# Chain of four attention layers over two image pairs

A Trainium2 kernel in raw Bass, and a series of changes to it. Each change is traced through the code, then its result is given.

The kernel takes four images as two pairs and runs three attention layers per pair through `score` and `mix`, with `turn` between them in layers 0 and 2, then a group-normalised eight-head layer split into `UNITS` = 8 units. For each unit, `stack` gathers queries and keys, `score3` and `maxima_of` find row maxima, `max_rows` and `add_max_rows` fold them into the queries, `score_t` and `exps_t` form the exponentials, and `mix3` weights the values. The tensor engine writes PSUM, the scalar and vector engines read it, GpSimd splits the maxima into high and low parts, and the sync queue moves most of the data. SBUF buffers rotate by unit, for example `QKS[u % 4]`, `QSA[u % 2]` and `E3[u % 3]`. Each engine runs its own list of calls, and every dependency between engines is an explicit wait on a semaphore's running count.

## The inputs

The reference program's inputs, by name, type and shape:

~~~text
x: float32 [4, 64, 16, 16]
L0_conv_Wq: float32 [32, 64]
L0_conv_bq: float32 [32]
L0_conv_Wk: float32 [32, 64]
L0_conv_bk: float32 [32]
L0_conv_Wv: float32 [64, 64]
L0_conv_bv: float32 [64]
L1_conv_Wf: float32 [8, 64]
L1_conv_bf: float32 [8]
L1_conv_Wg: float32 [8, 64]
L1_conv_bg: float32 [8]
L1_conv_Wh: float32 [64, 64]
L1_conv_bh: float32 [64]
L1_conv_gamma: float32 [1]
L2_conv_Wq: float32 [64, 64]
L2_conv_Wk: float32 [64, 64]
L2_conv_Wv: float32 [64, 64]
L2_conv_gamma: float32 [1]
L3_conv_gn_w: float32 [64]
L3_conv_gn_b: float32 [64]
L3_conv_qkv_w: float32 [192, 64]
L3_conv_qkv_b: float32 [192]
L3_conv_proj_w: float32 [64, 64]
L3_conv_proj_b: float32 [64]
L3_conv_gproj_w: float32 [64, 64]
L3_conv_gproj_b: float32 [64]
~~~

## The kernel

This version passes the check below. Parts that the changes do not touch are left out, as marked.

~~~python
from contextlib import ExitStack
import numpy as np
import concourse.bass as bass
from concourse import mybir
B, C, N = 4, 64, 256
PAIRS = 2
P = 128
HALF = N // 2
HID0 = 32
HID1 = 8
HEADS, HD = 8, 8
GROUP = 2
KINDS3 = 3
Q_LOW = (2, 3)
K_LOW = (1, 3)
QUAD = 32
MAXROW = KINDS3 * HD
HPG = P // QUAD
EPS = 1e-5
VALUES0 = 4
GROUPS = [
    [("w0", P), ("cols", 16)],
# ... lines 23 to 27 left out
COLS = ["b0", "b1", "bv0", "gamma1", "gamma2", "bq3", "bk3", "ones_rows",
        "gn_w", "gn_b", "proj_b", "gproj_b", "minus_ones_rows", "bv3"]
def places():
    at, where, spans = 0, {}, []
    for group in GROUPS:
        first = at
        for name, width in group:
            where[name] = (at, width)
            at += width
        spans.append((first, at))
    return where, spans, at
def conv_attention_chain(nc: bass.Bass, x: bass.AP, pack: bass.AP, out: bass.AP):
    f32, f32r = mybir.dt.float32, mybir.dt.float32r
    ALU, ACT, AX = mybir.AluOpType, mybir.ActivationFunctionType, mybir.AxisListType
# ... lines 42 to 44 left out
    R = range(PAIRS)
    UNITS = 4 * PAIRS
    with ExitStack() as ctx:
        def sb(name, shape, dt=f32):
            return ctx.enter_context(nc.sbuf_tensor(name, shape, dt))
        def pair_sb(name, shape, dt=f32):
            return [sb(f"{name}{p}", shape, dt) for p in R]
        def pair_sem(name):
            return [ctx.enter_context(nc.semaphore(f"{name}{p}")) for p in R]
        W = sb("W", [P, width])
        def w(name):
            a, n = where[name]
            return W[:, a:a + n]
        def col(name):
            a = where["cols"][0] + COLS.index(name)
            return W[:, a:a + 1]
# ... lines 61 to 65 left out
        X = pair_sb("X", [P, N])
# ... lines 67 to 69 left out
        V = pair_sb("V", [P, 2, P])
        VS = pair_sb("VS", [P, 2, P])
        NM = [[sb(f"NM{p}{b}", [P, 2]) for b in range(2)] for p in R]
        SUM = pair_sb("SUM", [P, 2, 2])
        RS = pair_sb("RS", [P, 2, 2])
        RB = pair_sb("RB", [P, N])
        ATT = pair_sb("ATT", [P, N])
        E = [[sb(f"E{p}{b}", [P, 2, N]) for b in range(2)] for p in R]
        ET = [[sb(f"ET{p}{b}", [P, 2, N]) for b in range(2)] for p in R]
        ST6 = pair_sb("ST6", [P, 6])
        MV = pair_sb("MV", [P, 2])
        GM = pair_sb("GM", [P, 9])
        half_pow = sb("half_pow", [P, 1])
        XN = pair_sb("XN", [P, N])
        QH, QL = pair_sb("QH", [P, N], f32r), pair_sb("QL", [P, N], f32r)
        KH, KL = pair_sb("KH", [P, N], f32r), pair_sb("KL", [P, N], f32r)
        sel = {k: sb(f"sel_{k}", [P, 2, HEADS, QUAD], f32r) for k in ("qh", "ql", "kh", "kl")}
        QKS = [sb(f"QKS{i}", [P, 2, N], f32r) for i in range(4)]
        QSA = [sb(f"QSA{i}", [P, N], f32r) for i in range(2)]
        NM3 = [sb(f"NM3{i}", [P, 2, HPG]) for i in range(2)]
        AUGW = [sb(f"AUGW{i}", [P, 2, P], f32r) for i in range(2)]
        E3 = [sb(f"E3{i}", [P, HPG, 2, N]) for i in range(3)]
        VA = pair_sb("VA", [P, 2, 2, HEADS, QUAD])
        OS = [sb(f"OS{i}", [P, 2, N]) for i in range(2)]
        R3 = [sb(f"R3{i}", [P, 4, HPG]) for i in range(2)]
        ON = pair_sb("ON", [P, 2, 2, C])
        OT = pair_sb("OT", [P, N])
        Y = pair_sb("Y", [P, N])
        PS = [ctx.enter_context(nc.psum_tensor(f"PS{p}", [P, 2048], f32)) for p in R]
# ... lines 99 to 113 left out
        w_loaded = [ctx.enter_context(nc.semaphore(f"w_loaded{g}")) for g in range(len(GROUPS))]
        prep_vector = ctx.enter_context(nc.semaphore("prep_vector"))
        ones_set = ctx.enter_context(nc.semaphore("ones_set"))
        idle_set = ctx.enter_context(nc.semaphore("idle_set"))
        prep_pool = ctx.enter_context(nc.semaphore("prep_pool"))
        q_made, k_made, v_made = pair_sem("q_made"), pair_sem("k_made"), pair_sem("v_made")
        q_out, k_out, v_out = pair_sem("q_out"), pair_sem("k_out"), pair_sem("v_out")
        a2_made = ctx.enter_context(nc.semaphore("a2_made"))
        a2_out = ctx.enter_context(nc.semaphore("a2_out"))
# ... lines 123 to 137 left out
        stacked, stack_out, scores3, maxima3, max_high, max_parts = (
            ctx.enter_context(nc.semaphore(n)) for n in
            ("stacked", "stack_out", "scores3", "maxima3", "max_high", "max_parts"))
        aug_made, aug_out, scores_t, exps3, mixed3 = (
            ctx.enter_context(nc.semaphore(n)) for n in
            ("aug_made", "aug_out", "scores_t", "exps3", "mixed3"))
        o_out, o_out_v, turned3, recips3, on_out = (
            ctx.enter_context(nc.semaphore(n))
            for n in ("o_out", "o_out_v", "turned3", "recips3", "on_out"))
        second_norm = ctx.enter_context(nc.semaphore("second_norm"))
        out_bias_made = ctx.enter_context(nc.semaphore("out_bias_made"))
        back_made, ot_out, proj_made = (
            ctx.enter_context(nc.semaphore(n)) for n in ("back_made", "ot_out", "proj_made"))
        y_out, stored = pair_sem("y_out"), pair_sem("stored")
        def rows_of_maxima(u):
            return AUGW[u % 2][:, :, :].rearrange("q h (j r) -> q h j r", r=QUAD)
        def t_of(u, two):
            return t_late if two == 1 and u >= 6 else t_banks
        def mix_of(u):
            if u == 6:
                return bank_b[0][:, 0:N]
            if u == 7:
                return bank_a[1][:, 0:N]
            return mix_bank[:, 0:N]
        def score_bank(two):
            return (s_low, s_high)[two]
        block = ctx.enter_context(nc.Block())
        @block.sync
        def _(sp):
            for p in R:
                sp.dma_start(X[p][:, :], x_pairs[p]).then_inc(x_loaded[p], 16)
            for g, (a, z) in enumerate(spans):
                if g not in (0, VALUES0):
                    sp.dma_start(W[:, a:z], pack[:, a:z]).then_inc(w_loaded[g], 16)
            for p in R:
                sp.wait_ge(y_out[p], 1)
                sp.dma_start(out_pairs[p], Y[p][:, :]).then_inc(stored[p], 16)
            for p in R:
                sp.wait_ge(stored[p], 16)
        ZEROED = 2 * PAIRS + len(sel) + 1
        PREPARED = ZEROED + PAIRS + 1 + 2 * KINDS3
        @block.gpsimd
        def _(pool):
# ... lines 181 to 199 left out
            def group_rstd(p):
                pool.wait_ge(stat[p], (5, 6)[p])
                pool.tensor_tensor(GM[p][:, 3:4], GM[p][:, 2:3], half_pow[:, :], ALU.pow)\
                    .then_inc(rstd[p], 1)
            def parts_of_maxima(u):
                rows, maxima_u = rows_of_maxima(u), NM3[u % 2][:, :, :]
                pool.wait_ge(maxima3, 2 * u + 2)
                if u >= 2:
                    pool.wait_ge(aug_made, u - 1)
                pool.tensor_copy(rows[:, :, :, MAXROW], maxima_u).then_inc(max_high, 1)
                pool.wait_ge(max_high, u + 1)
                pool.tensor_tensor(rows[:, :, :, MAXROW + 1], maxima_u,
                                   rows[:, :, :, MAXROW].bitcast(f32), ALU.subtract)\
                    .then_inc(max_parts, 1)
            def second_factors():
                m = GM[1]
                pool.wait_ge(rstd[1], 1)
                pool.tensor_tensor(m[:, 4:5], m[:, 3:4], col("gn_w"), ALU.mult)\
                    .then_inc(second_norm, 1)
                pool.wait_ge(second_norm, 1)
                pool.tensor_scalar(m[:, 5:6], m[:, 8:9], m[:, 4:5], col("gn_b"), ALU.mult,
                                   ALU.subtract).then_inc(second_norm, 1)
            def second_normalised():
                m = GM[1]
                pool.wait_ge(second_norm, 2)
                pool.tensor_scalar(m[:, 6:7], MV[1][:, 0:1], m[:, 4:5], m[:, 5:6], ALU.mult,
                                   ALU.subtract).then_inc(second_norm, 1)
                pool.tensor_scalar(XN[1][:, :], X[1][:, :], m[:, 4:5], m[:, 5:6], ALU.mult,
                                   ALU.subtract).then_inc(xn_out[1], 1)
            group_rstd(0)
            group_rstd(1)
            second_factors()
            parts_of_maxima(0)
            second_normalised()
            for u in range(1, UNITS):
                parts_of_maxima(u)
        @block.tensor
        def _(pe):
            def keep_clock(n, bank):
                for _ in range(n):
                    pe.matmul(bank[:, 0:N], idle[:, 0:P], idle[:, :], start=True, stop=True)
            def idle_rows():
                for r, bank in ((2, bank_d[0]), (3, bank_d[1])):
                    rows = slice(r * QUAD, (r + 1) * QUAD)
                    pe.matmul(bank[:, 0:N], idle[rows, 0:P].bitcast(f32),
                              idle[rows, :].bitcast(f32), start=True, stop=True)
            def halves(t, rows, half):
                return t[rows, half * HALF:(half + 1) * HALF]
            def values(layer, tokens, p):
                if layer == 0:
                    pe.wait_ge(w_loaded[VALUES0], 16)
                bank = v3_bank if layer == 3 else bank_c[p][:, 0:N]
                if layer == 3 and p == 1:
                    pe.wait_ge(stat[1], 8)
                for half in range(2):
                    mm = pe.matmul(bank[:, half * P:(half + 1) * P],
                                   tokens[:, half * HALF:(half + 1) * HALF], w(f"wv{layer}"),
                                   start=True, stop=True)
                mm.then_inc(v_made[p], 1)
            def values1(p):
                if p == 0:
                    pe.wait_ge(ones_set, 1)
                for half in range(2):
                    to = bank_c[p][:, N + half * P:N + (half + 1) * P]
                    pe.matmul(to, one_rows[:, :], w("vb1"), start=True, stop=False)
                    mm = pe.matmul(to, X[p][:, half * HALF:(half + 1) * HALF], w("wv1"),
                                   start=False, stop=True)
                mm.then_inc(v_made[p], 1)
            def spread_reciprocals(layer, p):
                pe.wait_ge(recips[p], layer + 1)
                if layer == 0 and p == 1:
                    pe.wait_ge(rows_out[0], 1)
                elif layer == 2:
                    pe.wait_ge(rows_out[1 - p], 1 + p)
                for half in range(2):
                    at = p * N + half * HALF
                    for b in range(2):
                        mm = pe.matmul(bank_d[1][b * C:(b + 1) * C, at:at + HALF],
                                       RS[p][:, b, half:half + 1].broadcast_to([P, C]),
                                       ident, start=True, stop=True)
                mm.then_inc(rows_made[p], 1)
            def project(layer, p):
                if layer == 0:
                    pe.wait_ge(x_loaded[p], 16)
                    if p == 0:
                        pe.wait_ge(w_loaded[0], 16)
                else:
                    if p == 0:
                        pe.wait_ge(w_loaded[layer], 16)
                    pe.wait_ge(x_new[p], layer)
                if layer == 2 and p == 0:
                    pe.wait_ge(a2_out, 1)
                lhs = A2[:, :] if layer == 2 else w(f"w{layer}")
                pe.matmul(bank_a[p][:, 0:N], lhs, X[p][:, :], start=True, stop=True)\
                    .then_inc(q_made[p], 1)
            def query_key_product():
                pe.wait_ge(w_loaded[2], 16)
                pe.matmul(bank_d[0][:, 0:P], w("nq2"), w("nk2"), start=True, stop=True)\
                    .then_inc(a2_made, 1)
            def out_bias_product():
                pe.wait_ge(w_loaded[3], 16)
                pe.matmul(bank_d[0][:, P:P + 1], w("wp3"), col("bv3"), start=True,
                          stop=True).then_inc(out_bias_made, 1)
            def score(layer, p):
                pe.wait_ge(q_out[p], layer + 1)
                if layer < 2:
                    pe.wait_ge(k_out[p], layer + 1)
                lhs = Qs[p]
                rhs = X[p] if layer == 2 else K0s[p]
                size = C if layer == 2 else QUAD
                for half in range(2):
                    for b in range(2):
                        rows = slice(b * size, (b + 1) * size)
                        bank = (bank_a, bank_b)[b][p]
                        mm = pe.matmul(bank[:, half * N:(half + 1) * N], halves(lhs, rows, half),
                                       rhs[rows, :], start=True, stop=True)
                        if half == 1:
                            mm.then_inc(scores[p], 1)
                    if layer == 0:
                        idle_rows()
            def turn(layer, b, p):
                bank = (bank_a, bank_b)[b][p]
                pe.wait_ge(exps[p], 2 * layer + b + 1)
                if layer == 0 and p == 0 and b == 0:
                    pe.wait_ge(w_loaded[1], 16)
                for m in range(2):
                    for n in range(2):
                        tp = pe.transpose(bank[:, m * N + n * HALF:m * N + (n + 1) * HALF],
                                          E[p][b][:, n, m * HALF:(m + 1) * HALF], ident)
                tp.then_inc(turned[p], 1)
            def mix(layer, p):
                pe.wait_ge(v_out[p], layer + 1)
                if layer != 1:
                    pe.wait_ge(turned_out[p], layer // 2 + 1)
                    pe.wait_ge(turned_out1[p], layer // 2 + 1)
                lhs, rhs = (VS[p], E[p]) if layer == 1 else (V[p], ET[p])
                for m in range(2):
                    for b in range(2):
# ... lines 338 to 341 left out
            def group_means(p):
                pe.wait_ge(stat[p], 2)
                if p == 1:
                    pe.wait_ge(v_out[0], 4)
                pe.matmul(mean_banks[p][:, 0:2], w("gavg"), MV[p][:, :], start=True, stop=True)\
                    .then_inc(group_mean[p], 1)
            def project3(p):
                if p == 0:
                    pe.wait_ge(w_loaded[3], 16)
                    pe.wait_ge(stat[0], 8)
                else:
                    pe.wait_ge(second_norm, 3)
                pe.matmul(mean_banks[p][:, 0:1], w("wg3"), GM[p][:, 6:7], start=True, stop=True)\
                    .then_inc(gfeat_made[p], 1)
                if p == 1:
                    return
                pe.wait_ge(xn_out[p], 1)
                pe.matmul(k3_banks[p], w("wk3"), XN[p][:, :], start=True, stop=True)\
                    .then_inc(k_made[p], 1)
                pe.matmul(q3_banks[p], w("wq3"), XN[p][:, :], start=True, stop=True)\
                    .then_inc(q_made[p], 1)
            def stack(u):
                p, b, g = u // 4, u // 2 % 2, u % 2
                if u == 0:
                    pe.wait_ge(prep_pool, PREPARED)
                else:
                    pe.wait_ge(stack_out, u)
                if u == 4:
                    pe.wait_ge(q_low[1], 1)
                for i, side, hi, lo, high, low in ((1, "k", KH, KL, k_high, k_low),
                                                   (0, "q", QH, QL, q_high, q_low)):
                    if u % 4 == 0:
                        pe.wait_ge(high[p], 1)
                        pe.wait_ge(low[p], 1)
                    for part, t in (("h", hi), ("l", lo)):
                        lhs = sel[side + part][:, b, g * HPG:(g + 1) * HPG, :]
                        mm = pe.matmul(stack_bank[:, i * N:(i + 1) * N],
                                       lhs.rearrange("c h r -> c (h r)"), t[p][:, :],
                                       start=(part == "h"), stop=(part == "l"))
                mm.then_inc(stacked, 1)
            def score3(u, two):
                pe.wait_ge(stack_out, u + 1)
                if u > 0:
                    pe.wait_ge(maxima3, 2 * u - 1 + two)
                elif two == 1:
                    pe.wait_ge(x_new[1], 3)
                bank = score_bank(two)
                for half in range(2):
                    for j in (2 * two, 2 * two + 1):
                        rows = slice(j * QUAD, j * QUAD + MAXROW)
                        at = (j % 2) * 2 * N + half * N
                        mm = pe.matmul(bank[:, at:at + N],
                                       QKS[u % 4][rows, 0, half * HALF:(half + 1) * HALF],
                                       QKS[u % 4][rows, 1, :], start=True, stop=True)
                mm.then_inc(scores3, 1)
            def max_rows(u):
                pe.wait_ge(max_parts, u + 1)
                if u == 1:
                    pe.wait_ge(stat[1], 8)
                elif u == 2:
                    pe.wait_ge(o_out, 1)
                elif u > 2:
                    pe.wait_ge(o_out, u - 2)
                for half in range(2):
                    mm = pe.matmul(row_bank[:, half * HALF:(half + 1) * HALF],
                                   AUGW[u % 2][:, half, :], ident_r[:, :], start=True, stop=True)
                mm.then_inc(aug_made, 1)
            def score_t(u, two):
                pe.wait_ge(aug_out, u + 1)
                if u == 0 and two == 0:
                    pe.wait_ge(turned_out[1], 2)
                    pe.wait_ge(turned_out1[1], 2)
                elif u == 6 and two == 1:
                    pe.wait_ge(maxima3, 2 * UNITS)
                elif u == 7:
                    pe.wait_ge(exps3, 13 + two)
                else:
                    pe.wait_ge(exps3, 2 * u + two)
                for m in range(2):
                    for j in (2 * two, 2 * two + 1):
                        rows = slice(j * QUAD, (j + 1) * QUAD)
                        at = (j % 2) * 2 * N + m * N
                        mm = pe.matmul(t_of(u, two)[:, at:at + N],
                                       QKS[u % 4][rows, 1, m * HALF:(m + 1) * HALF],
                                       QSA[u % 2][rows, :], start=True, stop=True)
                mm.then_inc(scores_t, 1)
            def mix3(u):
                p, b, g = u // 4, u // 2 % 2, u % 2
                pe.wait_ge(exps3, 2 * u + 2)
                pe.wait_ge(v_out[p], 4)
                if u < 6:
                    pe.wait_ge(aug_out, u + (3 if u else 2))
                if u == 0:
                    pe.wait_ge(v_out[1], 4)
                elif u < 6:
                    pe.wait_ge(o_out, u)
                if u == 6:
                    pe.wait_ge(maxima3, 2 * UNITS - 1)
                for m in range(2):
                    for j in range(HPG):
                        mm = pe.matmul(mix_of(u)[j * QUAD:(j + 1) * QUAD, :],
                                       VA[p][:, m, b, g * HPG + j, :], E3[u % 3][:, j, m, :],
                                       start=(m == 0), stop=(m == 1))
                mm.then_inc(mixed3, 1)
            def turn3(batch, groups, n):
                if n != 4:
                    pe.wait_ge(o_out, (2, 4, 5, 0, 6)[n - 1])
                if n in (3, 4):
                    pe.wait_ge(o_out_v, n - 2)
                if n in (3, 5):
                    pe.wait_ge(on_out, n - 1)
                if n == 1:
                    pe.wait_ge(stack_out, UNITS)
                if n == 2:
                    pe.wait_ge(maxima3, 2 * UNITS - 1)
                if n == 4:
                    pe.wait_ge(exps3, 15)
                bank = (stack_bank, turn_bank, turn_bank, turn_late)[batch]
                for g in groups:
                    for half in range(2):
                        at = (2 * g + half) * P
                        tp = pe.transpose(bank[:, at:at + P],
                                          OS[batch % 2][:, g, half * HALF:(half + 1) * HALF], ident)
                tp.then_inc(turned3, 1)
            def back3(p):
                pe.wait_ge(on_out, (2, 5)[p])
                bank = (stack_bank, back_late)[p]
                if p == 1:
                    pe.wait_ge(exps3, 2 * UNITS)
                for half in range(2):
                    tp = pe.transpose(bank[:, half * HALF:(half + 1) * HALF],
                                      ON[p][:, half, :, :].rearrange("q b c -> q (b c)"), ident)
                tp.then_inc(back_made, 1)
            def out3(p):
                pe.wait_ge(ot_out, p + 1)
                bank = (stack_bank, back_late)[p]
                pe.matmul(bank[:, 0:N], w("wp3"), OT[p][:, :], start=True, stop=True)\
                    .then_inc(proj_made, 1)
            def project_second():
                pe.wait_ge(stack_out, 4)
                pe.wait_ge(xn_out[1], 1)
                pe.matmul(k3_banks[1], w("wk3"), XN[1][:, :], start=True, stop=True)\
                    .then_inc(k_made[1], 1)
                pe.matmul(q3_banks[1], w("wq3"), XN[1][:, :], start=True, stop=True)\
                    .then_inc(q_made[1], 1)
            pe.wait_ge(idle_set, 1)
            keep_clock(9, bank_d[0])
            project(0, 0)
            project(0, 1)
            keep_clock(1, bank_d[0])
            score(0, 0)
            score(0, 1)
            values(0, X[0], 0)
            values(0, X[1], 1)
            keep_clock(3, bank_d[0])
            turn(0, 0, 0)
            turn(0, 1, 0)
            spread_reciprocals(0, 0)
            mix(0, 0)
            query_key_product()
            turn(0, 0, 1)
            project(1, 0)
            turn(0, 1, 1)
            spread_reciprocals(0, 1)
            score(1, 0)
            mix(0, 1)
            values1(0)
# ... lines 509 to 522 left out
            mix(2, 0)
            keep_clock(4, bank_b[0])
            turn(2, 0, 1)
            values(2, X[1], 1)
            group_means(0)
            turn(2, 1, 1)
            spread_reciprocals(2, 1)
            keep_clock(6, bank_b[0])
            project3(0)
            mix(2, 1)
            stack(0)
            values(3, XN[0], 0)
            score3(0, 0)
            score3(0, 1)
            stack(1)
            group_means(1)
            keep_clock(4, bank_b[1])
            score3(1, 0)
            stack(2)
            keep_clock(4, bank_b[1])
            score3(1, 1)
            keep_clock(2, bank_b[1])
            max_rows(0)
            stack(3)
            score_t(0, 0)
            score3(2, 0)
            project3(1)
            project_second()
            score_t(0, 1)
            max_rows(1)
            score3(2, 1)
            values(3, XN[1], 1)
            score_t(1, 0)
            score3(3, 0)
            mix3(0)
            score_t(1, 1)
            score3(3, 1)
            max_rows(2)
            stack(4)
            score_t(2, 0)
            score3(4, 0)
            stack(5)
            max_rows(3)
            score_t(2, 1)
            score3(4, 1)
            mix3(1)
            score_t(3, 0)
            score3(5, 0)
            stack(6)
            max_rows(4)
            score_t(3, 1)
            score3(5, 1)
            mix3(2)
            score_t(4, 0)
            score3(6, 0)
            stack(7)
            max_rows(5)
            score_t(4, 1)
            score3(6, 1)
            mix3(3)
            score_t(5, 0)
            score3(7, 0)
            turn3(0, (0, 1), 1)
            max_rows(6)
            score_t(5, 1)
            score3(7, 1)
            mix3(4)
            score_t(6, 0)
            score_t(6, 1)
            max_rows(7)
            turn3(1, (0, 1), 2)
            score_t(7, 0)
            mix3(5)
            score_t(7, 1)
            mix3(6)
            turn3(2, (0, 1), 3)
            mix3(7)
            turn3(3, (0,), 4)
            back3(0)
            pe.wait_ge(exps3, 2 * UNITS)
            turn3(3, (1,), 5)
            out3(0)
            keep_clock(2, spare_late)
            back3(1)
            keep_clock(3, spare_late)
            out3(1)
        @block.scalar
        def _(act):
            def queries(layer, p):
                if layer == 0 and p == 0:
                    act.wait_ge(w_loaded[0], 16)
                act.wait_ge(q_made[p], layer + 1)
                if layer < 2:
                    rows = slice(0, 2 * HID0)
                    act.activation(Qs[p][rows, :], bank_a[p][rows, 0:N], ACT.Identity,
                                   bias=col(f"b{layer}")[rows, :]).then_inc(q_out[p], 1)
                else:
                    act.activation(Qs[p][:, :], bank_a[p][:, 0:N], ACT.Copy).then_inc(q_out[p], 1)
            def product_out():
                act.wait_ge(a2_made, 1)
                act.activation(A2[:, :], bank_d[0][:, 0:P], ACT.Copy).then_inc(a2_out, 1)
            def values_copy(layer, p):
                act.wait_ge(v_made[p], layer + 1)
                act.activation(V[p][:, :, :].rearrange("t h c -> t (h c)"), bank_c[p][:, 0:N],
                               ACT.Copy).then_inc(v_out[p], 1)
            def exponents(layer, b, p):
                bank = (bank_a, bank_b)[b][p]
                act.wait_ge(maxima[p], 2 * layer + b + 1)
                for half in range(2):
                    e = act.activation(E[p][b][:, half, :], bank[:, half * N:(half + 1) * N],
                                       ACT.Exp, bias=NM[p][b][:, half:half + 1],
                                       accum_out=SUM[p][:, b, half:half + 1])
                e.then_inc(exps[p], 1)
            def reciprocals_copy(layer, p):
                act.wait_ge(rows_made[p], layer // 2 + 1)
                act.activation(RB[p][:, :], bank_d[1][:, p * N:(p + 1) * N], ACT.Copy)\
                    .then_inc(rows_out[p], 1)
            def turned_copy(layer, p):
                act.wait_ge(turned[p], 2 * (layer // 2) + 1)
                act.activation(ET[p][0][:, :, :].rearrange("m h n -> m (h n)"), bank_a[p][:, :],
                               ACT.Copy).then_inc(turned_out[p], 1)
            def high_parts(p):
                act.wait_ge(k_made[p], 1)
                act.wait_ge(stat[p], (9, 7)[p])
                if p == 1:
                    act.wait_ge(q_made[1], 4)
                act.activation(KH[p][:, :], k3_banks[p], ACT.Identity, bias=GM[p][:, 2:3])\
                    .then_inc(k_high[p], 1)
                act.wait_ge(q_made[p], 4)
                act.activation(QH[p][:, :], q3_banks[p], ACT.Identity, bias=col("bq3"))\
                    .then_inc(q_high[p], 1)
            def values3(p):
                act.wait_ge(v_made[p], 4)
                if p == 0:
                    act.wait_ge(prep_pool, PREPARED)
                else:
                    act.wait_ge(aug_out, 2)
                act.activation(VA[p].rearrange("t h b e r -> t (h b) e r")[:, :, :, 0:HD],
                               v3_bank.rearrange("t (x e d) -> t x e d", e=HEADS, d=HD),
                               ACT.Copy).then_inc(v_out[p], 1)
            def stack_copy(u):
                act.wait_ge(stacked, u + 1)
                if u >= 4:
                    act.wait_ge(scores_t, 2 * u - 6)
                act.activation(QKS[u % 4][:, :, :].rearrange("r i n -> r (i n)"), stack_bank[:, :],
                               ACT.Identity, bias=col("ones_rows")).then_inc(stack_out, 1)
            def exps_t(u, two):
                act.wait_ge(scores_t, 2 * u + two + 1)
                if u >= 3:
                    act.wait_ge(mixed3, u - 2)
                act.activation(
                    E3[u % 3][:, 2 * two:2 * two + 2, :, :].rearrange("k j m q -> k (j m q)"),
                    t_of(u, two)[:, :], ACT.Exp, scale=float(HD) ** -0.5).then_inc(exps3, 1)
            def o_copy(u):
                act.wait_ge(mixed3, u + 1)
                if u >= 4:
                    act.wait_ge(turned3, u // 2 - 1)
                act.activation(OS[u // 2 % 2][:, u % 2, :], mix_of(u), ACT.Copy).then_inc(o_out, 1)
            def ot_copy(p):
                act.wait_ge(back_made, p + 1)
                act.activation(OT[p][:, :], (stack_bank, back_late)[p][:, 0:N], ACT.Copy)\
                    .then_inc(ot_out, 1)
# ... lines 685 to 718 left out
            reciprocals_copy(2, 1)
            high_parts(0)
            stack_copy(0)
            values3(0)
            stack_copy(1)
            stack_copy(2)
            stack_copy(3)
            exps_t(0, 0)
            high_parts(1)
            exps_t(0, 1)
            values3(1)
            exps_t(1, 0)
            o_copy(0)
            exps_t(1, 1)
            stack_copy(4)
            exps_t(2, 0)
            stack_copy(5)
            exps_t(2, 1)
            o_copy(1)
            exps_t(3, 0)
            stack_copy(6)
            exps_t(3, 1)
            o_copy(2)
            exps_t(4, 0)
            stack_copy(7)
            exps_t(4, 1)
            o_copy(3)
            exps_t(5, 0)
            exps_t(5, 1)
            o_copy(4)
            exps_t(6, 0)
            exps_t(6, 1)
            exps_t(7, 0)
            exps_t(7, 1)
            o_copy(7)
            ot_copy(0)
            ot_copy(1)
        @block.vector
        def _(dve):
            dve.memset(idle[:, :].bitcast(f32), 0.0).then_inc(idle_set, 1)
            dve.wait_ge(w_loaded[0], 16)
            for i, name in enumerate(("bk3", "proj_b")):
                dve.scalar_tensor_tensor(feature_bias[:, i:i + 1], col("gproj_b"), 0.1, col(name),
                                         ALU.mult, ALU.add).then_inc(prep_vector, 1)
            def keys(layer, p):
                rows = slice(2 * HID0, 4 * HID0)
                dve.wait_ge(q_made[p], layer + 1)
                dve.tensor_scalar(K0s[p][:, :], bank_a[p][rows, 0:N], col(f"b{layer}")[rows, :],
                                  None, ALU.add).then_inc(k_out[p], 1)
            def row_maxima(layer, b, p):
                bank = (bank_a, bank_b)[b][p]
                dve.wait_ge(scores[p], 2 * layer + b + 1)
                dve.tensor_reduce(NM[p][b][:, :], bank.rearrange("r (h c) -> r h c", h=2), AX.X,
                                  ALU.max, negate=True).then_inc(maxima[p], 1)
            def reciprocals(layer, p):
                dve.wait_ge(exps[p], 2 * layer + 2)
                dve.reciprocal(RS[p][:, :, :], SUM[p][:, :, :]).then_inc(recips[p], 1)
            def scale_values(p):
                dve.wait_ge(v_made[p], 2)
                dve.wait_ge(recips[p], 2)
                dve.tensor_tensor(
                    VS[p].rearrange("t h (b c) -> t h b c", b=2),
                    bank_c[p][:, N:2 * N].rearrange("t (h b c) -> t h b c", h=2, b=2),
                    RS[p].rearrange("t b h -> t h b").unsqueeze(3).broadcast_to([P, 2, 2, C]),
                    ALU.mult).then_inc(v_out[p], 1)
            def turned_copy(layer, p):
                dve.wait_ge(turned[p], 2 * (layer // 2) + 2)
                dve.tensor_copy(ET[p][1][:, :, :].rearrange("m h n -> m (h n)"), bank_b[p][:, :])\
                    .then_inc(turned_out1[p], 1)
# ... lines 788 to 801 left out
            def small(p, n, ins):
                ins.then_inc(stat[p], 1)
                dve.wait_ge(stat[p], n)
            def statistics(p):
                dve.wait_ge(x_new[p], 3)
                small(p, 1, dve.bn_stats(ST6[p][:, :], X[p][:, :]))
                small(p, 2, dve.bn_aggr(MV[p][:, :], ST6[p][:, :]))
            def group_variance(p):
                m = GM[p]
                dve.wait_ge(group_mean[p], 1)
                if p == 1:
                    dve.tensor_copy(m[:, 8:9], mean_banks[1][:, 0:1]).then_inc(stat[1], 1)
                dve.tensor_tensor(m[:, 0:1], MV[p][:, 0:1], mean_banks[p][:, 0:1], ALU.subtract)\
                    .then_inc(stat[p], 1)
                small(p, 4 + p, dve.tensor_scalar(m[:, 7:8], mean_banks[p][:, 1:2], EPS, None,
                                                  ALU.add))
                small(p, 5 + p, dve.scalar_tensor_tensor(m[:, 2:3], m[:, 0:1], m[:, 0:1], m[:, 7:8],
                                                     ALU.mult, ALU.add))
            def normalise():
                p, m = 0, GM[0]
                dve.wait_ge(rstd[p], 1)
                small(p, 6, dve.tensor_tensor(m[:, 4:5], m[:, 3:4], col("gn_w"), ALU.mult))
                small(p, 7, dve.scalar_tensor_tensor(m[:, 5:6], mean_banks[p][:, 0:1], m[:, 4:5],
                                                     col("gn_b"), ALU.mult, ALU.subtract))
                dve.scalar_tensor_tensor(m[:, 6:7], MV[p][:, 0:1], m[:, 4:5], m[:, 5:6],
                                         ALU.mult, ALU.subtract).then_inc(stat[p], 1)
                dve.tensor_scalar(XN[p][:, :], X[p][:, :], m[:, 4:5], m[:, 5:6], ALU.mult,
                                  ALU.subtract).then_inc(xn_out[p], 1)
            def out_bias():
                dve.wait_ge(out_bias_made, 1)
                dve.wait_ge(prep_vector, 2)
                dve.tensor_tensor(feature_bias[:, 1:2], bank_d[0][:, P:P + 1],
                                  feature_bias[:, 1:2], ALU.add).then_inc(prep_vector, 1)
            def global_feature(p):
                m = GM[p]
                dve.wait_ge(gfeat_made[p], 1)
                if p == 0:
                    dve.wait_ge(prep_vector, 3)
                for column, i in ((2, 0), (1, 1)):
                    dve.scalar_tensor_tensor(m[:, column:column + 1], mean_banks[p][:, 0:1], 0.1,
                                             feature_bias[:, i:i + 1], ALU.mult, ALU.add)\
                        .then_inc(stat[p], 1)
            def low_queries(p):
                dve.wait_ge(q_high[p], 1)
                dve.scalar_tensor_tensor(QL[p][:, :], q3_banks[p], col("bq3"),
                                         QH[p][:, :].bitcast(f32), ALU.add, ALU.subtract)\
                    .then_inc(q_low[p], 1)
            def low_keys(p):
                dve.wait_ge(k_high[p], 1)
                if p == 1:
                    dve.wait_ge(q_high[1], 1)
                dve.scalar_tensor_tensor(KL[p][:, :], k3_banks[p], GM[p][:, 2:3],
                                         KH[p][:, :].bitcast(f32), ALU.add, ALU.subtract)\
                    .then_inc(k_low[p], 1)
            def maxima_of(u, two):
                dve.wait_ge(scores3, 2 * u + two + 1)
                if u >= 2:
                    dve.wait_ge(max_parts, u - 1)
                to = NM3[u % 2][:, :, 2 * two:2 * two + 2].rearrange("q h j -> q j h")
                dve.tensor_reduce(to, score_bank(two).rearrange("q (j h k) -> q j h k", j=2, h=2),
                                  AX.X, ALU.max, negate=True).then_inc(maxima3, 1)
            def add_max_rows(u):
                dve.wait_ge(aug_made, u + 1)
                if u == 1:
                    dve.wait_ge(v_made[1], 4)
                if u >= 2:
                    dve.wait_ge(scores_t, 2 * u - 2)
                dve.scalar_tensor_tensor(QSA[u % 2][:, :], row_bank, col("minus_ones_rows"),
                                         QKS[u % 4][:, 0, :].bitcast(f32), ALU.add, ALU.add)\
                    .then_inc(aug_out, 1)
            def o_copy_v(u):
                dve.wait_ge(mixed3, u + 1)
                dve.wait_ge(turned3, u // 2 - 1)
                dve.tensor_copy(OS[u // 2 % 2][:, u % 2, :], mix_of(u)).then_inc(o_out_v, 1)
# ... lines 876 to 891 left out
            def result(p):
                dve.wait_ge(proj_made, p + 1)
                dve.scalar_tensor_tensor(Y[p][:, :], (stack_bank, back_late)[p][:, 0:N],
                                         GM[p][:, 1:2], X[p][:, :], ALU.add, ALU.add)\
                    .then_inc(y_out[p], 1)
# ... lines 897 to 934 left out
            low_keys(0)
            low_queries(0)
            residual(2, 1)
            statistics(1)
            maxima_of(0, 0)
            group_variance(1)
            maxima_of(0, 1)
            maxima_of(1, 0)
            add_max_rows(0)
            maxima_of(1, 1)
            global_feature(1)
            maxima_of(2, 0)
            add_max_rows(1)
            maxima_of(2, 1)
            low_keys(1)
            low_queries(1)
            maxima_of(3, 0)
            add_max_rows(2)
            maxima_of(3, 1)
            maxima_of(4, 0)
            add_max_rows(3)
            maxima_of(4, 1)
            maxima_of(5, 0)
            add_max_rows(4)
            maxima_of(5, 1)
            maxima_of(6, 0)
            add_max_rows(5)
            maxima_of(6, 1)
            maxima_of(7, 0)
            add_max_rows(6)
            maxima_of(7, 1)
            divide3(0, (0, 1), 1)
            add_max_rows(7)
# ... lines 968 to 975 left out
def packed(i):
    where, _, width = places()
    pack = np.zeros((P, width), np.float32)
    def put(name, t):
        a, n = where[name]
        pack[:t.shape[0], a:a + t.shape[1]] = t
    def both(name, wt):
        a, _ = where[name]
        for b in range(2):
            pack[b * C:(b + 1) * C, a + b * C:a + b * C + wt.shape[1]] = wt
    def column(name, v):
        pack[:, where["cols"][0] + COLS.index(name)] = v
# ... lines 988 to 1007 left out
    pack[0:1, where["vb1"][0]:where["vb1"][0] + P] = np.tile(i["L1_conv_bh"], 2)
    column("b0", np.concatenate([np.tile(i["L0_conv_bq"], 2), np.tile(i["L0_conv_bk"], 2)]))
# ... lines 1010 to 1013 left out
    column("bv0", np.tile(i["L0_conv_bv"], 2))
    column("gamma1", i["L1_conv_gamma"][0])
    column("gamma2", i["L2_conv_gamma"][0])
    column("bq3", np.tile(qkv_b[0:C], 2))
    column("bk3", np.tile(qkv_b[C:2 * C], 2))
    column("bv3", np.tile(qkv_b[2 * C:], 2))
    for name, v in (("gn_w", i["L3_conv_gn_w"]), ("gn_b", i["L3_conv_gn_b"]),
                    ("proj_b", i["L3_conv_proj_b"]), ("gproj_b", i["L3_conv_gproj_b"])):
        column(name, np.tile(v, 2))
# ... lines 1023 to 1029 left out
def kernel(**inputs):
    import concourse.bacc as bacc
    from concourse.bass_utils import run_bass_kernel_spmd
    inputs = {k: np.asarray(v) for k, v in inputs.items()}
    arrays = {"x": np.ascontiguousarray(inputs["x"]), "pack": packed(inputs)}
    nc = bacc.Bacc("TRN2", target_bir_lowering=False, num_devices=1)
    args = [nc.dram_tensor(n, a.shape, mybir.dt.from_np(a.dtype), kind="ExternalInput").ap()
            for n, a in arrays.items()]
    args.append(nc.dram_tensor("out", (B, C, 16, 16), mybir.dt.float32, kind="ExternalOutput").ap())
    conv_attention_chain(nc, *args)
    return run_bass_kernel_spmd(nc, [arrays], core_ids=[0]).results[0]["out"]
~~~

## The check

Each version is built for the chip and then run in the instruction-level simulator with its race detector on. The run must end, and the outputs must be finite and agree with the reference within bounds. A version can fail by a data race (a PSUM bank conflict among them), a semaphore race, a deadlock, NaN or inf, wrong values, a read of memory that it has not written, or a refusal by the build. The simulator fills memory that was never written with NaN and refuses most reads of bytes that still belong to an earlier tile.

## Change 1, to the kernel above

~~~diff
--- before.py
+++ after.py
@@ -238,11 +238,6 @@
             def keep_clock(n, bank):
                 for _ in range(n):
                     pe.matmul(bank[:, 0:N], idle[:, 0:P], idle[:, :], start=True, stop=True)
-            def idle_rows():
-                for r, bank in ((2, bank_d[0]), (3, bank_d[1])):
-                    rows = slice(r * QUAD, (r + 1) * QUAD)
-                    pe.matmul(bank[:, 0:N], idle[rows, 0:P].bitcast(f32),
-                              idle[rows, :].bitcast(f32), start=True, stop=True)
             def halves(t, rows, half):
                 return t[rows, half * HALF:(half + 1) * HALF]
             def values(layer, tokens, p):
@@ -315,8 +310,6 @@
                                        rhs[rows, :], start=True, stop=True)
                         if half == 1:
                             mm.then_inc(scores[p], 1)
-                    if layer == 0:
-                        idle_rows()
             def turn(layer, b, p):
                 bank = (bank_a, bank_b)[b][p]
                 pe.wait_ge(exps[p], 2 * layer + b + 1)
@@ -351,10 +344,9 @@
                     pe.wait_ge(stat[0], 8)
                 else:
                     pe.wait_ge(second_norm, 3)
+                    pe.wait_ge(stack_out, 4)
                 pe.matmul(mean_banks[p][:, 0:1], w("wg3"), GM[p][:, 6:7], start=True, stop=True)\
                     .then_inc(gfeat_made[p], 1)
-                if p == 1:
-                    return
                 pe.wait_ge(xn_out[p], 1)
                 pe.matmul(k3_banks[p], w("wk3"), XN[p][:, :], start=True, stop=True)\
                     .then_inc(k_made[p], 1)
@@ -366,8 +358,6 @@
                     pe.wait_ge(prep_pool, PREPARED)
                 else:
                     pe.wait_ge(stack_out, u)
-                if u == 4:
-                    pe.wait_ge(q_low[1], 1)
                 for i, side, hi, lo, high, low in ((1, "k", KH, KL, k_high, k_low),
                                                    (0, "q", QH, QL, q_high, q_low)):
                     if u % 4 == 0:
@@ -399,7 +389,7 @@
                 if u == 1:
                     pe.wait_ge(stat[1], 8)
                 elif u == 2:
-                    pe.wait_ge(o_out, 1)
+                    pe.wait_ge(v_out[1], 4)
                 elif u > 2:
                     pe.wait_ge(o_out, u - 2)
                 for half in range(2):
@@ -430,10 +420,8 @@
                 pe.wait_ge(exps3, 2 * u + 2)
                 pe.wait_ge(v_out[p], 4)
                 if u < 6:
-                    pe.wait_ge(aug_out, u + (3 if u else 2))
-                if u == 0:
-                    pe.wait_ge(v_out[1], 4)
-                elif u < 6:
+                    pe.wait_ge(aug_out, u + 3)
+                if 0 < u < 6:
                     pe.wait_ge(o_out, u)
                 if u == 6:
                     pe.wait_ge(maxima3, 2 * UNITS - 1)
@@ -477,23 +465,16 @@
                 bank = (stack_bank, back_late)[p]
                 pe.matmul(bank[:, 0:N], w("wp3"), OT[p][:, :], start=True, stop=True)\
                     .then_inc(proj_made, 1)
-            def project_second():
-                pe.wait_ge(stack_out, 4)
-                pe.wait_ge(xn_out[1], 1)
-                pe.matmul(k3_banks[1], w("wk3"), XN[1][:, :], start=True, stop=True)\
-                    .then_inc(k_made[1], 1)
-                pe.matmul(q3_banks[1], w("wq3"), XN[1][:, :], start=True, stop=True)\
-                    .then_inc(q_made[1], 1)
             pe.wait_ge(idle_set, 1)
             keep_clock(9, bank_d[0])
             project(0, 0)
             project(0, 1)
-            keep_clock(1, bank_d[0])
             score(0, 0)
+            keep_clock(2, bank_d[0])
             score(0, 1)
             values(0, X[0], 0)
             values(0, X[1], 1)
-            keep_clock(3, bank_d[0])
+            keep_clock(4, bank_d[0])
             turn(0, 0, 0)
             turn(0, 1, 0)
             spread_reciprocals(0, 0)
@@ -539,53 +520,52 @@
             keep_clock(4, bank_b[1])
             score3(1, 0)
             stack(2)
-            keep_clock(4, bank_b[1])
+            keep_clock(6, bank_b[1])
             score3(1, 1)
-            keep_clock(2, bank_b[1])
             max_rows(0)
             stack(3)
+            keep_clock(2, bank_b[1])
             score_t(0, 0)
             score3(2, 0)
             project3(1)
-            project_second()
+            score3(2, 1)
             score_t(0, 1)
             max_rows(1)
-            score3(2, 1)
             values(3, XN[1], 1)
             score_t(1, 0)
             score3(3, 0)
-            mix3(0)
-            score_t(1, 1)
             score3(3, 1)
             max_rows(2)
             stack(4)
+            score_t(1, 1)
+            mix3(0)
             score_t(2, 0)
             score3(4, 0)
+            score3(4, 1)
+            max_rows(3)
             stack(5)
-            max_rows(3)
             score_t(2, 1)
-            score3(4, 1)
             mix3(1)
             score_t(3, 0)
             score3(5, 0)
+            score3(5, 1)
+            max_rows(4)
             stack(6)
-            max_rows(4)
             score_t(3, 1)
-            score3(5, 1)
             mix3(2)
             score_t(4, 0)
             score3(6, 0)
+            score3(6, 1)
+            max_rows(5)
             stack(7)
-            max_rows(5)
             score_t(4, 1)
-            score3(6, 1)
             mix3(3)
             score_t(5, 0)
             score3(7, 0)
+            score3(7, 1)
+            max_rows(6)
             turn3(0, (0, 1), 1)
-            max_rows(6)
             score_t(5, 1)
-            score3(7, 1)
             mix3(4)
             score_t(6, 0)
             score_t(6, 1)
@@ -596,8 +576,8 @@
             score_t(7, 1)
             mix3(6)
             turn3(2, (0, 1), 3)
+            turn3(3, (0,), 4)
             mix3(7)
-            turn3(3, (0,), 4)
             back3(0)
             pe.wait_ge(exps3, 2 * UNITS)
             turn3(3, (1,), 5)
@@ -728,9 +708,9 @@
             exps_t(0, 1)
             values3(1)
             exps_t(1, 0)
+            stack_copy(4)
+            exps_t(1, 1)
             o_copy(0)
-            exps_t(1, 1)
-            stack_copy(4)
             exps_t(2, 0)
             stack_copy(5)
             exps_t(2, 1)
@@ -944,8 +924,8 @@
             maxima_of(1, 1)
             global_feature(1)
             maxima_of(2, 0)
+            maxima_of(2, 1)
             add_max_rows(1)
-            maxima_of(2, 1)
             low_keys(1)
             low_queries(1)
             maxima_of(3, 0)
~~~

The change removes `idle_rows` and the `q_low[1]` wait in `stack`, folds `project_second` into `project3`, edits waits in `max_rows` and `mix3`, and reorders calls on three engines. Two things are to be checked: whether `low_queries(1)` has finished reading `q3_banks[1]` before `stack(4)` writes `stack_bank`, and whether each `aug_out` wait in `mix3` is met by work that does not itself wait on that `mix3`.

`project3(1)` writes `k3_banks[1]` and `q3_banks[1]` after `pe.wait_ge(stack_out, 4)`, the count of `stack_copy(3)`, which points to their reusing the bank of `stack_bank`, as does the removed wait ahead of both sides. DVE reads them in `low_keys(1)`, then `low_queries(1)`. `stack(4)` starts with side `"k"`: once `k_high[1]` and `k_low[1]` are 1 it writes `stack_bank[:, N:2 * N]`, and it waits for `q_low[1]` only at side `"q"`. Earlier PE waits reach no further. `maxima3` 6 and `aug_out` 2 come from `maxima_of(2, 1)` and `add_max_rows(1)`, both ahead of `low_keys(1)`, and `v_out[1]` 4 asks no more of DVE than `aug_out` 2. The first `"k"` matmul can therefore write while `low_queries(1)` reads. The Trainium skill's page "PSUM — Partial Sum Buffer" says two engines on one bank and quadrant collide.

`mix3(u)` below 6 waits for `aug_out` u + 3, made by `add_max_rows(u + 2)`. The `max_rows(u + 2)` behind it stands earlier on PE and needs `v_out[1]` 4 for u = 0, or `o_out` u, which follows `mix3(u - 1)`. No `mix3` feeds its own wait, but the pair in `stack(4)` stays unordered.

Verdict: it fails with a data race.

Result: the version failed with a data race.

~~~text
PsumBankConflict: PSUM bank conflict (core 0): PE WRITE(PS0) and the earlier DVE READ(PS0) both use PSUM bank 3, partitions 0-31, and nothing orders them: the earlier instruction is DVE instruction #73 and engine PE is only synchronized with DVE instructions through #72. Two engines may not access one 2048-byte PSUM bank within the same 32-partition quadrant at the same time, reads included and whether or not their bytes overlap (here partitions 0-127 on DVE and 0-127 on PE): the bank is one single-ported RAM per partition and the hardware does not arbitrate. On trn2 the NEFF runs to completion and NRT reports TRAINIUM_NC_ERROR_TYPE_PSUM_COLLISION (NRT_EXEC_COMPLETED_WITH_ERR, code 1004), a colliding read can return corrupted data and a colliding Activation or DVE write is mostly dropped; measured for every pairing of a PE write, an Activation read or write and a DVE read or write in one block, clean across quadrants and across banks. Order the two with a semaphore wait, or put them on different banks. (neuron-cc's scheduler fences such pairs, in a pass concourse does not run; Tile serializes the accesses to each PSUM bank.)
[cut]
~~~

## Change 2, to the kernel above

This one passes the check and is taken as given; a later change starts from it.

~~~diff
--- before.py
+++ after.py
@@ -238,11 +238,6 @@
             def keep_clock(n, bank):
                 for _ in range(n):
                     pe.matmul(bank[:, 0:N], idle[:, 0:P], idle[:, :], start=True, stop=True)
-            def idle_rows():
-                for r, bank in ((2, bank_d[0]), (3, bank_d[1])):
-                    rows = slice(r * QUAD, (r + 1) * QUAD)
-                    pe.matmul(bank[:, 0:N], idle[rows, 0:P].bitcast(f32),
-                              idle[rows, :].bitcast(f32), start=True, stop=True)
             def halves(t, rows, half):
                 return t[rows, half * HALF:(half + 1) * HALF]
             def values(layer, tokens, p):
@@ -315,8 +310,6 @@
                                        rhs[rows, :], start=True, stop=True)
                         if half == 1:
                             mm.then_inc(scores[p], 1)
-                    if layer == 0:
-                        idle_rows()
             def turn(layer, b, p):
                 bank = (bank_a, bank_b)[b][p]
                 pe.wait_ge(exps[p], 2 * layer + b + 1)
@@ -351,10 +344,9 @@
                     pe.wait_ge(stat[0], 8)
                 else:
                     pe.wait_ge(second_norm, 3)
+                    pe.wait_ge(stack_out, 4)
                 pe.matmul(mean_banks[p][:, 0:1], w("wg3"), GM[p][:, 6:7], start=True, stop=True)\
                     .then_inc(gfeat_made[p], 1)
-                if p == 1:
-                    return
                 pe.wait_ge(xn_out[p], 1)
                 pe.matmul(k3_banks[p], w("wk3"), XN[p][:, :], start=True, stop=True)\
                     .then_inc(k_made[p], 1)
@@ -399,7 +391,7 @@
                 if u == 1:
                     pe.wait_ge(stat[1], 8)
                 elif u == 2:
-                    pe.wait_ge(o_out, 1)
+                    pe.wait_ge(v_out[1], 4)
                 elif u > 2:
                     pe.wait_ge(o_out, u - 2)
                 for half in range(2):
@@ -430,10 +422,8 @@
                 pe.wait_ge(exps3, 2 * u + 2)
                 pe.wait_ge(v_out[p], 4)
                 if u < 6:
-                    pe.wait_ge(aug_out, u + (3 if u else 2))
-                if u == 0:
-                    pe.wait_ge(v_out[1], 4)
-                elif u < 6:
+                    pe.wait_ge(aug_out, u + 3)
+                if 0 < u < 6:
                     pe.wait_ge(o_out, u)
                 if u == 6:
                     pe.wait_ge(maxima3, 2 * UNITS - 1)
@@ -477,13 +467,6 @@
                 bank = (stack_bank, back_late)[p]
                 pe.matmul(bank[:, 0:N], w("wp3"), OT[p][:, :], start=True, stop=True)\
                     .then_inc(proj_made, 1)
-            def project_second():
-                pe.wait_ge(stack_out, 4)
-                pe.wait_ge(xn_out[1], 1)
-                pe.matmul(k3_banks[1], w("wk3"), XN[1][:, :], start=True, stop=True)\
-                    .then_inc(k_made[1], 1)
-                pe.matmul(q3_banks[1], w("wq3"), XN[1][:, :], start=True, stop=True)\
-                    .then_inc(q_made[1], 1)
             pe.wait_ge(idle_set, 1)
             keep_clock(9, bank_d[0])
             project(0, 0)
@@ -539,53 +522,52 @@
             keep_clock(4, bank_b[1])
             score3(1, 0)
             stack(2)
-            keep_clock(4, bank_b[1])
+            keep_clock(6, bank_b[1])
             score3(1, 1)
-            keep_clock(2, bank_b[1])
             max_rows(0)
             stack(3)
+            keep_clock(2, bank_b[1])
             score_t(0, 0)
             score3(2, 0)
             project3(1)
-            project_second()
+            score3(2, 1)
             score_t(0, 1)
             max_rows(1)
-            score3(2, 1)
             values(3, XN[1], 1)
             score_t(1, 0)
             score3(3, 0)
-            mix3(0)
-            score_t(1, 1)
             score3(3, 1)
             max_rows(2)
             stack(4)
+            score_t(1, 1)
+            mix3(0)
             score_t(2, 0)
             score3(4, 0)
+            score3(4, 1)
+            max_rows(3)
             stack(5)
-            max_rows(3)
             score_t(2, 1)
-            score3(4, 1)
             mix3(1)
             score_t(3, 0)
             score3(5, 0)
+            score3(5, 1)
+            max_rows(4)
             stack(6)
-            max_rows(4)
             score_t(3, 1)
-            score3(5, 1)
             mix3(2)
             score_t(4, 0)
             score3(6, 0)
+            score3(6, 1)
+            max_rows(5)
             stack(7)
-            max_rows(5)
             score_t(4, 1)
-            score3(6, 1)
             mix3(3)
             score_t(5, 0)
             score3(7, 0)
+            score3(7, 1)
+            max_rows(6)
             turn3(0, (0, 1), 1)
-            max_rows(6)
             score_t(5, 1)
-            score3(7, 1)
             mix3(4)
             score_t(6, 0)
             score_t(6, 1)
@@ -596,8 +578,8 @@
             score_t(7, 1)
             mix3(6)
             turn3(2, (0, 1), 3)
+            turn3(3, (0,), 4)
             mix3(7)
-            turn3(3, (0,), 4)
             back3(0)
             pe.wait_ge(exps3, 2 * UNITS)
             turn3(3, (1,), 5)
@@ -728,9 +710,9 @@
             exps_t(0, 1)
             values3(1)
             exps_t(1, 0)
+            stack_copy(4)
+            exps_t(1, 1)
             o_copy(0)
-            exps_t(1, 1)
-            stack_copy(4)
             exps_t(2, 0)
             stack_copy(5)
             exps_t(2, 1)
@@ -944,8 +926,8 @@
             maxima_of(1, 1)
             global_feature(1)
             maxima_of(2, 0)
+            maxima_of(2, 1)
             add_max_rows(1)
-            maxima_of(2, 1)
             low_keys(1)
             low_queries(1)
             maxima_of(3, 0)
~~~

## Change 3, to the kernel above

~~~diff
--- before.py
+++ after.py
@@ -488,12 +488,12 @@
             keep_clock(9, bank_d[0])
             project(0, 0)
             project(0, 1)
-            keep_clock(1, bank_d[0])
             score(0, 0)
+            keep_clock(2, bank_d[0])
             score(0, 1)
             values(0, X[0], 0)
             values(0, X[1], 1)
-            keep_clock(3, bank_d[0])
+            keep_clock(4, bank_d[0])
             turn(0, 0, 0)
             turn(0, 1, 0)
             spread_reciprocals(0, 0)
@@ -539,11 +539,11 @@
             keep_clock(4, bank_b[1])
             score3(1, 0)
             stack(2)
-            keep_clock(4, bank_b[1])
+            keep_clock(6, bank_b[1])
             score3(1, 1)
-            keep_clock(2, bank_b[1])
             max_rows(0)
             stack(3)
+            keep_clock(2, bank_b[1])
             score_t(0, 0)
             score3(2, 0)
             project3(1)
~~~

The change moves and resizes several `keep_clock` calls on the tensor engine, around `score(0, 0)`, before `turn(0, 0, 0)`, and between `stack(2)` and `score_t(0, 0)`. Two things are to be checked: whether `bank_d[0]` holds no live data when the calls after `score(0, 0)` and before `turn(0, 0, 0)` write it, and whether `bank_b[1]` holds none when the call after `stack(3)` writes it.

Up to `turn(0, 0, 0)`, PE's `project` writes `bank_a`, `score` writes `bank_a` and `bank_b`, `values` writes `bank_c`, and `idle_rows` writes `bank_d` from the zeroed `idle`. The printed readers of `bank_d[0]` by that name are `product_out`, behind `a2_made` 1, and `out_bias`, behind `out_bias_made` 1. Their writer calls come after `mix(0, 0)` with `start=True`. The Trainium skill's page "TensorE: Matmul & The Clock Gate" says matmuls start and complete in program order, so those writes replace the idle ones and `bank_d[0]` held nothing live.

The last copy out of `bank_b[1]`, `turned_copy(2, 1)` on DVE, makes `turned_out1[1]` 2; `mix(2, 1)` waits for 2 and precedes `stack(0)`. `score_t(0, 0)` waits for the copies out of `bank_a[1]` and `bank_b[1]` before writing `t_banks`, so that region is handed to it, and it follows the moved call with `start=True`. `row_bank` lies elsewhere: the kernel lets `score_t(2, 1)` write `t_banks` while `add_max_rows(3)` reads `row_bank`. `stack_bank` does too, since `keep_clock` already follows `stack(2)` while `stack_copy(2)` may read. `keep_clock` itself holds no wait or increment.

Verdict: it passes the check.

Result: the version passed the check.

## Change 4, to the kernel above

~~~diff
--- before.py
+++ after.py
@@ -238,11 +238,6 @@
             def keep_clock(n, bank):
                 for _ in range(n):
                     pe.matmul(bank[:, 0:N], idle[:, 0:P], idle[:, :], start=True, stop=True)
-            def idle_rows():
-                for r, bank in ((2, bank_d[0]), (3, bank_d[1])):
-                    rows = slice(r * QUAD, (r + 1) * QUAD)
-                    pe.matmul(bank[:, 0:N], idle[rows, 0:P].bitcast(f32),
-                              idle[rows, :].bitcast(f32), start=True, stop=True)
             def halves(t, rows, half):
                 return t[rows, half * HALF:(half + 1) * HALF]
             def values(layer, tokens, p):
@@ -315,8 +310,6 @@
                                        rhs[rows, :], start=True, stop=True)
                         if half == 1:
                             mm.then_inc(scores[p], 1)
-                    if layer == 0:
-                        idle_rows()
             def turn(layer, b, p):
                 bank = (bank_a, bank_b)[b][p]
                 pe.wait_ge(exps[p], 2 * layer + b + 1)
~~~

The change deletes `idle_rows` and its call in `score` for layer 0, so those matmuls into `bank_d[0]` and `bank_d[1]` are no longer issued. Two things are to be checked: whether every later read of `bank_d[0]` and `bank_d[1]` covers only elements written by another matmul, and whether the `scores[p]` increments and the order of the `score` matmuls still satisfy `row_maxima`.

`reciprocals_copy` reads `bank_d[1][:, p * N:(p + 1) * N]` on 128 partitions. `spread_reciprocals` writes rows `b * C:(b + 1) * C` for b = 0 and 1, which is 64 + 64 partitions, over two halves of 128 columns, so all 256 columns are filled before `rows_made[p]` rises. `product_out` reads `bank_d[0][:, 0:P]`, which `query_key_product` fills, and `out_bias` reads column `P`, which `out_bias_product` fills. All three writers use `start=True`, so they overwrite whatever the has-written bits say. `stack_copy` takes 512 columns of `stack_bank`, and `stack` fills both halves of 256. No such read takes an element from the removed matmuls.

`idle_rows` carried no `then_inc`. In `score`, `mm.then_inc(scores[p], 1)` fires at half 1 for b = 0 and b = 1, two per layer, and `row_maxima` waits for `2 * layer + b + 1`, which is 1 and 2 in layer 0. The Trainium skill's page "TensorE: Matmul & The Clock Gate" says matmuls complete in program order, so the half-1 increment for b also covers half 0 of the same bank. The removed calls sat between those matmuls without changing their sequence.

Verdict: it passes the check.

Result: the version passed the check.

## Change 5, on top of change 2

~~~diff
--- before.py
+++ after.py
@@ -471,12 +471,12 @@
             keep_clock(9, bank_d[0])
             project(0, 0)
             project(0, 1)
-            keep_clock(1, bank_d[0])
             score(0, 0)
+            keep_clock(2, bank_d[0])
             score(0, 1)
             values(0, X[0], 0)
             values(0, X[1], 1)
-            keep_clock(3, bank_d[0])
+            keep_clock(4, bank_d[0])
             turn(0, 0, 0)
             turn(0, 1, 0)
             spread_reciprocals(0, 0)
@@ -550,17 +550,17 @@
             mix3(1)
             score_t(3, 0)
             score3(5, 0)
+            stack(6)
+            max_rows(4)
+            score_t(3, 1)
             score3(5, 1)
-            max_rows(4)
-            stack(6)
-            score_t(3, 1)
             mix3(2)
             score_t(4, 0)
             score3(6, 0)
+            stack(7)
+            max_rows(5)
+            score_t(4, 1)
             score3(6, 1)
-            max_rows(5)
-            stack(7)
-            score_t(4, 1)
             mix3(3)
             score_t(5, 0)
             score3(7, 0)
~~~

The change resizes two `keep_clock` calls, moving one of them past `score(0, 0)`, and issues `score3(5, 1)` and `score3(6, 1)` after the neighbouring `stack`, `max_rows` and `score_t` calls. Two things are to be checked: whether the waits of `max_rows(4)` and `max_rows(5)` can be met before those `score3` calls issue, and whether `bank_d[0]` holds no live data when `keep_clock` writes it.

`max_rows(4)` waits for `max_parts` 5 and `o_out` 2. `parts_of_maxima(4)` needs `maxima3` 10, hence `scores3` 10 from `score3(4, 1)`, and `o_copy(1)` needs `mix3(1)`; both stand earlier on PE. `max_rows(5)` needs `max_parts` 6, hence `scores3` 12 from `score3(5, 1)`, and `o_out` 3 after `mix3(2)`, also earlier. `score_t(3, 1)` and `score_t(4, 1)` need `exps3` 7 and 9, fed by `score_t(3, 0)` and `score_t(4, 0)`. Ahead of `add_max_rows(4)` and `add_max_rows(5)`, DVE needs `scores3` 11 and 13, from `score3(5, 0)` and `score3(6, 0)`. No wait needs a delayed call issued after it. Those calls read `QKS[1]` and `QKS[2]`, while `stack_copy(6)` and `stack_copy(7)` fill `QKS[2]` and `QKS[3]`, so neither loses its operand.

`project`, `score` and `values`, issued up to `turn(0, 0, 0)`, write `bank_a`, `bank_b` and `bank_c`. By that name `bank_d[0]` is read by `product_out` and `out_bias`, behind `a2_made` 1 and `out_bias_made` 1. `query_key_product` and `out_bias_product` raise those counts, are called after `mix(0, 0)`, and write with `start=True`. Nothing live is there when `keep_clock` writes.

Verdict: it passes the check.

Result: the version passed the check.
